# A change to a kernel

A Trainium2 kernel in raw Bass. Each change is traced through the code before it is run; then its result is given, and at the end why.

## The inputs

The reference program's inputs, by name, type and shape:

~~~text
x: float32 [32, 64, 512]
ctx_4096: float32 [32, 64, 512]
mask_1x1xSxS2_ff0: float32 [1, 1, 64, 64]
g_xattn: float32 [1]
g_ffn: float32 [1]
L0_xattn_Wq: float32 [4096, 512]
L0_xattn_Wk: float32 [1024, 512]
L0_xattn_Wv: float32 [1024, 512]
L0_xattn_Wo: float32 [512, 4096]
L0_xattn_q_norm_w: float32 [128]
L0_xattn_k_norm_w: float32 [128]
L0_ffn_gate_w: float32 [16, 512]
L0_ffn_w_gate_up: float32 [16, 256, 512]
L0_ffn_w_down: float32 [16, 512, 128]
L0_ffn_shared_w_gate_up: float32 [1024, 512]
L0_ffn_shared_w_down: float32 [512, 512]
~~~

## The kernel

This version passes the check below. Parts that the changes do not touch are left out, as marked.

~~~python
from contextlib import ExitStack
import numpy as np
import concourse.bass as bass
from concourse import mybir
F32 = mybir.dt.float32
F32R = mybir.dt.float32r
BF16 = mybir.dt.bfloat16
I32 = mybir.dt.int32
U32 = mybir.dt.uint32
ALU = mybir.AluOpType
ACT = mybir.ActivationFunctionType
AX = mybir.AxisListType.X
P = 128
B, S, D = 32, 64, 512
T = B * S
KD = D // P
H, KVH, HD = 32, 8, 128
HG = H // KVH
NT = T // P
CT = 2 * P
NC = T // CT
CB = CT // S
STEPS = KVH * NC
E, EI = 16, 128
SI = 512
NB = (2 * T + E * (P - 1)) // P + 1
NBX = NB + 2
EPS = 1e-5
KV_PIECES = ((0, 1024), (1024, 2048), (2048, 4096), (4096, 6144), (6144, 8192))
def build(nc, x, ctxT, wk, wv, w_att, w_shd, mask, g_x, g_f, q_w, k_w, gate, w_gu, w_dn, out):
    kbuf = nc.dram_tensor("kbuf", [STEPS, P, CT], F32, kind="Internal").ap()
    vbuf = nc.dram_tensor("vbuf", [STEPS, P, CT], F32, kind="Internal").ap()
    h2buf = nc.dram_tensor("h2buf", [T, D], F32, kind="Internal").ap()
    ybuf = nc.dram_tensor("ybuf", [NB * P, D], F32, kind="Internal").ap()
    slotbuf = nc.dram_tensor("slotbuf", [NB * P, 1], I32, kind="Internal").ap()
    k_st = kbuf.rearrange("(g c) p (b t) -> c b p g t", g=KVH, b=2)
    v_st = vbuf.rearrange("(g c) p (b t) -> c b p g t", g=KVH, b=2)
    h2_t = h2buf.rearrange("(n p) d -> n p d", p=P)
    y_t = ybuf.rearrange("(n p) d -> n p d", p=P)
    with ExitStack() as ctx:
        def sb(name, shape, dt=F32, stack=ctx):
            return stack.enter_context(nc.sbuf_tensor(name, shape, dt))
        def sem(name):
            return ctx.enter_context(nc.semaphore(name))
# ... lines 45 to 60 left out
        acc = sb("acc", [P, NT, D])
        accf = acc[:].rearrange("p n d -> p (n d)")
        with ExitStack() as a:
            hT = sb("hT", [P, NC, 2, KD, CT], F32R, a)
        wgu = sb("wgu", [P, E, KD * 2 * EI])
        with ExitStack() as a:
            W = [[sb(f"w{p}{'hl'[q]}", [P, 4096], F32R, a) for q in range(2)] for p in range(2)]
# ... lines 68 to 120 left out
        rsr = sb("rsr", [P, NT])
        cw = sb("cw", [P, 2, NT])
        slf = sb("slf", [P, 2, NT])
        sli = sb("sli", [P, 2, NT], I32)
        nbk = sb("nbk", [P, E])
        endb = sb("endb", [P, E])
        stb = sb("stb", [P, E])
        ebf = sb("ebf", [1, NBX])
        ebi = sb("ebi", [1, NBX], I32)
        srow = sb("srow", [NB, P], I32)
        srowf = sb("srowf", [NB, P])
        icur = [sb(f"icur{q}", [P, 1], I32) for q in range(2)]
        st3 = sb("st3", [P, NT, 6])
        mv3 = sb("mv3", [P, NT, 2])
        ve3 = sb("ve3", [P, NT])
        rs3 = sb("rs3", [P, NT])
        graw = sb("graw", [P, KD * E])
        with ExitStack() as a:
            g_hl = sb("g_hl", [P, KD, P], F32R, a)
        with ExitStack() as a:
            xg = [sb(f"xg{q}", [P, D], F32, a) for q in range(2)]
        ra = sb("ra", [P, NT, E])
        rb = sb("rb", [P, NT, E])
        oh1 = sb("oh1", [P, NT, E])
        oh2 = sb("oh2", [P, NT, E])
        sgt = [sb(f"sgt{q}", [P, D]) for q in range(1)]
# ... lines 147 to 149 left out
        PS = [ctx.enter_context(nc.psum_tensor(f"ps{q}", [P, 512], F32)) for q in range(8)]
# ... lines 151 to 164 left out
            sem("q_done"), sem("q_copy"), sem("q_sq"), sem("ss_done"), sem("q_var"), sem("q_rt"))
        s_done, s_scaled, s_masked, s_max, s_sub, s_exp, s_sum, s_rcp, p_ready = (
            sem("s_done"), sem("s_scaled"), sem("s_masked"), sem("s_max"), sem("s_sub"), sem("s_exp"),
            sem("s_sum"), sem("s_rcp"), sem("p_ready"))
        sq_pool, sq_b1, sq_r, sq_b2, sq_b3, v_split, pT_hi = (
            sem("sq_pool"), sem("sq_b1"), sem("sq_r"), sem("sq_b2"), sem("sq_b3"), sem("v_split"), sem("pT_hi"))
        pT_done, pT_evac, pv_done, a_hi, a_lo, o_done, acc_done = (
            sem("pT_done"), sem("pT_evac"), sem("pv_done"), sem("a_hi"), sem("a_lo"), sem("o_done"),
            sem("acc_done"))
        x3_in, x1_done, st_done, mv_done, var3, rt3, h2_done, h2_stored, h2T_done, h2T_hi, h2T_lo = (
            [sem("x3_in0"), sem("x3_in1")], sem("x1_done"), sem("st_done"), sem("mv_done"), sem("var3"), sem("rt3"),
            sem("h2_done"), [sem(f"h2_stored{q}") for q in range(4)], sem("h2T_done"), sem("h2T_hi"), sem("h2T_lo"))
        shd_in, shd_hi, shd_lo = sem("shd_in"), sem("shd_hi"), sem("shd_lo")
        g_in, g_hi_ok, g_lo_ok, lg_done, lg_evac, lgt_done = (
            sem("g_in"), sem("g_hi_ok"), sem("g_lo_ok"), sem("lg_done"), sem("lg_evac"), sem("lgt_done"))
        tri_ok, rank_out = sem("tri_ok"), sem("rank_out")
        rt_sub, rt_exp, rt_dve, rank_in, rank_done, slot_ok = (
            sem("rt_sub"), sem("rt_exp"), sem("rt_dve"), sem("rank_in"), sem("rank_done"), sem("slot_ok"))
        zero_st, scat, srow_in, srow_f, srowT, sidx_ok = (
            sem("zero_st"), sem("scat"), sem("srow_in"), sem("srow_f"), sem("srowT"),
            sem("sidx_ok"))
# ... lines 186 to 188 left out
        wgu_in, wdn_in = sem("wgu_in"), sem("wdn_in")
# ... lines 190 to 198 left out
        def _(sp):
# ... lines 200 to 238 left out
            sp.dma_start(graw[:], gate).then_inc(g_in, 16)
            def next_loads(i, x_tiles=None):
                sp.wait_ge(s_done, i + 1)
                sp.dma_start(kt[:].rearrange("p b t -> p (b t)"), kbuf[i + 1]).then_inc(kt_in, 16)
                sp.wait_ge(v_split, 2 * i + 2)
                sp.dma_start(vt[:].rearrange("p b t -> p (b t)"), vbuf[i + 1]).then_inc(vt_in, 16)
                if x_tiles is not None:
                    x_tiles()
                sp.wait_ge(w_hi, i + 8)
                sp.wait_ge(w_lo, i + 8)
                sp.dma_start(wraw[:], w_att[i + NC]).then_inc(wr_in, 16)
            with sp.Fori(0, STEPS - NC) as i:
                next_loads(i)
            next_loads(STEPS - NC)
            sp.dma_start(xt3[0][:], x[0]).then_inc(x3_in[0], 16)
            sp.dma_start(xt3[1][:], x[1]).then_inc(x3_in[1], 16)
            next_loads(STEPS - NC + 1)
            with sp.Fori(0, NC - 3) as t:
                def x_tiles():
                    for q in range(2):
                        sp.wait_ge(x1_done, 2 * t + 1 + q)
                        sp.dma_start(xt3[q][:], x[2 * t + 2 + q]).then_inc(x3_in[q], 16)
                next_loads(t + STEPS - NC + 2, x_tiles)
            sp.wait_ge(w_hi, STEPS + 7)
            sp.wait_ge(w_lo, STEPS + 7)
            sp.dma_start(wraw[:], w_att[STEPS - 1 + NC]).then_inc(wr_in, 16)
            sp.wait_ge(pT_done, STEPS)
            sp.dma_start(draw[:], w_shd).then_inc(shd_in, 16)
            sp.dma_start(slotbuf.rearrange("(p b) o -> p (b o)", p=P), zi[:]).then_inc(zero_st, 16)
            for n in range(2 * (NC - 2), NT):
                sp.wait_ge(x1_done, n - 1)
                sp.dma_start(xt3[n % 2][:], x[n]).then_inc(x3_in[n % 2], 16)
            with sp.Fori(0, NT // 4) as m:
                for q in range(4):
                    sp.wait_ge(h2_done, 4 * m + q + 1)
                    sp.dma_start(h2_t[4 * m + q], h2[q][:]).then_inc(h2_stored[q], 16)
            for q in range(4):
                sp.wait_ge(h2_stored[q], 16 * (NT // 4) + 16)
            sp.wait_ge(shd_lo, 1)
            sp.wait_ge(slot_ok, 1)
            sp.dma_start(wdn[:], w_dn.rearrange("e p n -> p e n")).then_inc(wdn_in, 16)
            def load_gate_up(c):
                sp.wait_ge(gu_done, 8 * c + 8)
                sp.dma_start(wgu[:, bass.ds(4 * c, 4), :],
                             w_gu[bass.ds(4 * c, 4)].rearrange("e p n -> p e n")).then_inc(wgu_in, 16)
            with sp.Fori(0, 3) as c:
                load_gate_up(c)
# ... lines 286 to 289 left out
                for q in range(2):
                    b = 2 * bb + q
                    sp.wait_ge(ye_ok, b + 3)
                    sp.dma_start(y_t[b], ye[q][:]).then_inc(y_st[q], 16)
            with sp.Fori(0, NT) as n:
                sp.wait_ge(add2, n + 1)
                sp.dma_start(out[n], acc[:, n, :]).then_inc(out_st, 16)
            sp.wait_ge(out_st, 16 * NT)
            sp.wait_ge(wdn_in, 16)
        @block.gpsimd
        def _(pool):
            pool.memset(mhalf[:], -0.5).then_inc(pool_const, 1)
            pool.memset(ident[:], 0.0).then_inc(ident_ok, 1)
            pool.wait_ge(ident_ok, 1)
            pool.affine_select(out=ident[:], in_=ident[:], compare_op=ALU.not_equal, fill=1.0, base=0,
                               pattern=[[-1, P]], channel_multiplier=1).then_inc(ident_ok, 1)
            pool.memset(zi[:], 0).then_inc(pool_const, 1)
            pool.memset(sidx[:], 0).then_inc(pool_const, 1)
            pool.memset(ones[:], 1.0).then_inc(pool_const, 1)
# ... lines 309 to 313 left out
            pool.iota(iota_e[:], pattern=[[1, E]], base=0, channel_multiplier=0,
                      allow_small_or_imprecise_dtypes=True).then_inc(pool_const, 1)
            pool.iota(iota_b[:], pattern=[[1, NBX]], base=0, channel_multiplier=0,
                      allow_small_or_imprecise_dtypes=True).then_inc(pool_const, 1)
            pool.iota(tok[:], pattern=[[P, NT]], base=0, channel_multiplier=1).then_inc(pool_const, 1)
            pool.wait_ge(pool_const, 10)
# ... lines 320 to 334 left out
            def split_squares(j):
                flat = lambda t: t.rearrange("p b h s -> p (b h s)")
                part = [flat(sqb[:, z, 0]) for z in range(3)]
                pool.wait_ge(q_sq, 2 * j + 1)
                pool.wait_ge(sq_b1, 2 * j + 1)
                pool.tensor_tensor(flat(sq[:, 0]), flat(sq[:, 0]), part[0], ALU.subtract).then_inc(sq_pool, 1)
                pool.wait_ge(sq_pool, 3 * j + 1)
                pool.sem_inc(pool_mark, 1)
                pool.tensor_copy(part[1], flat(sq[:, 0])).then_inc(sq_pool, 1)
                pool.wait_ge(sq_pool, 3 * j + 2)
                pool.tensor_tensor(part[2], flat(sq[:, 0]), part[1], ALU.subtract).then_inc(sq_pool, 1)
            def inverse_root(j):
                pool.wait_ge(q_var, j + 1)
                pool.tensor_tensor(qr[:], qv[:], mhalf[:, 0:8], ALU.pow).then_inc(q_rt, 1)
# ... lines 349 to 357 left out
            for z in range(2):
                ts = slice(z * 8, z * 8 + 8)
                pool.wait_ge(var3, z + 1)
                pool.tensor_tensor(rs3[:, ts], ve3[:, ts], mhalf[:, 0:8], ALU.pow).then_inc(rt3, 1)
            pool.wait_ge(shd_hi, 1)
            pool.wait_ge(o_done, 2 * STEPS + 1)
# ... lines 364 to 390 left out
        def pv_view(bp, b2):
            return PS[4 + b2][:, bp * 256:(bp + 1) * 256].rearrange("p (h s) -> p h s", s=S)
        def split_product(pe, dst, l_hi, l_lo, r_hi, r_lo, first, last):
            pe.matmul(dst, l_hi, r_lo, start=first, stop=False)
            pe.matmul(dst, l_lo, r_hi, start=False, stop=False)
            return pe.matmul(dst, l_hi, r_hi, start=False, stop=last)
        @block.tensor
        def _(pe):
# ... lines 399 to 402 left out
            def kv_half(j, cp, tt):
                for k in range(KD):
                    if j == 0 and k % 2 == 0:
                        pe.wait_ge(kvw_lo, k // 2 + 1)
                    w = slice((j % 2) * 2048 + k * 512, (j % 2) * 2048 + (k + 1) * 512)
                    ts = slice(tt * P, (tt + 1) * P)
                    mm = split_product(pe, PS[j][:], c_hi[cp][:, k, ts], c_lo[cp][:, k, ts],
                                       W[j // 2][0][:, w], W[j // 2][1][:, w], k == 0, k == KD - 1)
                return mm
# ... lines 412 to 438 left out
            def q_head(hp, h, chunk, w):
                for k in range(KD):
                    c0 = k * 512 + (2 * hp + h) * P
                    hc = [hT[:, bass.ds(chunk, 1), x_, k, :].rearrange("p a t -> p (a t)") for x_ in range(2)]
                    mm = split_product(pe, PS[hp][:, h * CT:(h + 1) * CT], w[0][:, c0:c0 + P],
                                       w[1][:, c0:c0 + P], hc[0], hc[1], k == 0, k == KD - 1)
                return mm
            def scores(j):
                pe.wait_ge(q_copy, 2 * j + 2)
                pe.wait_ge(kt_in, 16 * j + 16)
                for hp in range(2):
                    for b in range(CB):
                        for h in range(2):
                            mm = pe.matmul(PS[3][h * S:(h + 1) * S, (CB * hp + b) * S:(CB * hp + b + 1) * S],
                                           qs[:, hp, b, h], kt[:, b, :], start=True, stop=True)
                mm.then_inc(s_done, 1)
            def q_sums(j):
                pe.wait_ge(sq_pool, 3 * j + 3)
                pe.wait_ge(sq_b1, 2 * j + 2)
                pe.wait_ge(sq_b2, j + 1)
                pe.wait_ge(sq_b3, j + 1)
                for hp in range(2):
                    for b in range(CB):
                        for z in range(3):
                            mm = pe.matmul(PS[2][:, CB * hp + b:CB * hp + b + 1],
                                           sqb[:, z, hp, b].rearrange("p h s -> p (h s)"), onec[:],
                                           start=(z == 0), stop=(z == 2))
                mm.then_inc(ss_done, 1)
            def project_out(bp, w_o, heads):
                for h in heads:
                    c0 = 2048 + h * 512
                    lh, ll = (t[:, bp, h].rearrange("p b s -> p (b s)") for t in (ah, al))
                    mm = split_product(pe, PS[6 + bp][:], lh, ll, w_o[0][:, c0:c0 + 512],
                                       w_o[1][:, c0:c0 + 512], h == 0, h == HG - 1)
                if heads[-1] == HG - 1:
                    mm.then_inc(o_done, 1)
            def transpose_probs(i):
                for m in range(4):
                    if m % 2 == 0:
                        pe.wait_ge(p_ready, 2 * i + 1 + m // 2)
                    src = pb[:, CB * (m // 2) + 2 * (m % 2):CB * (m // 2) + 2 * (m % 2) + 2, :]
                    mm = pe.transpose(PS[2 + m % 2][:, m // 2 * P:(m // 2 + 1) * P], src.rearrange("p b s -> p (b s)"), ident[:])
                mm.then_inc(pT_done, 1)
# ... lines 482 to 522 left out
            q_sums(0)
            def group(i0, p, last=False):
                step(i0, 1, W[p], W[p], W[1 - p], None, i0 + 8)
                with pe.Fori(0, NC - 2) as t:
                    step(i0 + 1 + t, t + 2, W[p], W[p], W[p], None, i0 + 8)
                if not last:
                    step(i0 + NC - 1, 0, W[1 - p], W[p], W[p], i0 + 12, i0 + 8)
# ... lines 530 to 541 left out
            pe.wait_ge(a_lo, 4 * STEPS + 2)
            pe.wait_ge(acc_done, 2 * STEPS)
            project_out(0, W[1], (0, 1, 2, 3))
            pe.wait_ge(a_hi, 4 * STEPS + 4)
            pe.wait_ge(a_lo, 4 * STEPS + 4)
            pe.wait_ge(acc_done, 2 * STEPS + 1)
            project_out(1, W[1], (0, 1, 2, 3))
            pe.wait_ge(g_lo_ok, 1)
            def transpose_h2(n):
                pe.wait_ge(h2_done, n + 1)
                if n >= 4:
                    pe.wait_ge(h2T_lo, n - 3)
                for k in range(KD):
                    mm = pe.transpose(PS[n % 4][:, k * P:(k + 1) * P], h2[n % 4][:, k * P:(k + 1) * P], ident[:])
                mm.then_inc(h2T_done, 1)
            for n in range(4):
                transpose_h2(n)
            for c in range(4):
                if c < 3:
                    for n in range(4 * c + 4, 4 * c + 8):
                        transpose_h2(n)
                pe.wait_ge(h2T_hi, 4 * c + 4)
                pe.wait_ge(h2T_lo, 4 * c + 4)
                if c == 2:
                    pe.wait_ge(acc_done, 2 * STEPS + 3)
# ... lines 567 to 571 left out
            def gate_up(c, it, halves=(0, 1)):
                if halves[0] == 0:
                    pe.wait_ge(act_f, 4 * c + it + 1)
                for u in halves:
                    for k in range(KD):
                        c0 = k * 2 * SI + u * SI + it * P
                        mm = split_product(pe, PS[2 * (it % 2) + u][:], W[0][0][:, c0:c0 + P],
                                           W[0][1][:, c0:c0 + P], hT[:, bass.ds(2 * c, 2), 0, k, :],
                                           hT[:, bass.ds(2 * c, 2), 1, k, :], k == 0, k == KD - 1)
                    mm.then_inc(gu_done, 1)
            def down(c, it):
                pe.wait_ge(act_lo, 4 * c + it + 1)
                for tl in range(4):
                    if it == 0:
                        pe.wait_ge(sh_done, 4 * c + tl + 1)
                    c0 = it * 512
                    mm = split_product(pe, PS[4 + tl][:], W[1][1][:, c0 + tl * P:c0 + (tl + 1) * P],
                                       W[1][1][:, 2048 + c0 + tl * P:2048 + c0 + (tl + 1) * P],
                                       W[1][0][:, c0:c0 + 512], W[1][0][:, 2048 + c0:2048 + c0 + 512],
                                       it == 0, it == 3)
                    if it == 3:
                        mm.then_inc(dn_done, 1)
            def shared(c):
                for it in range(3):
                    gate_up(c, it)
                down(c, 0)
                gate_up(c, 3)
                for it in range(1, 4):
                    down(c, it)
# ... lines 601 to 632 left out
            def expert_T(b, q):
                pe.wait_ge(xg_in[q], 8 * (b - q) + 16)
                for k in range(KD):
                    mm = pe.transpose(PS[q][:, k * P:(k + 1) * P], xg[q][:, k * P:(k + 1) * P], ident[:])
                mm.then_inc(xgT_done, 1)
            def expert_gate_up(b, q, e, ks):
                for k in ks:
                    mm = pe.matmul(PS[2 + q][:, 0:2 * EI], xgT[q][:, k, :],
                                   wgu[:, bass.ds(e, 1), k * 2 * EI:(k + 1) * 2 * EI].rearrange("p a n -> p (a n)"),
                                   start=(k == 0), stop=(k == KD - 1))
                if ks[-1] == KD - 1:
                    mm.then_inc(eg_done, 1)
            def expert_of(b):
                return pe.value_load(ebi[0:1, bass.ds(b, 1)], min_val=0, max_val=E - 1)
            def expert_down(b, q):
                e = expert_of(b)
                pe.wait_ge(eT_evac, b + 1)
                pe.wait_ge(ye_ok, b + 1)
                pe.matmul(PS[5 + q][:], acteT[:], wdn[:, bass.ds(e, 1), :].rearrange("p a n -> p (a n)"),
                          start=True, stop=True).then_inc(ed_done, 1)
            pe.wait_ge(wdn_in, 16)
            pe.wait_ge(wgu_in, 64)
            pe.wait_ge(act_lo, 16)
            expert_T(0, 0)
            expert_T(1, 1)
            pe.wait_ge(xgT_evac, 1)
            expert_gate_up(0, 0, expert_of(0), range(KD))
            with pe.Fori(0, NB // 2) as m:
                for q in range(2):
                    b = 2 * m + q
                    expert_T(b + 2, q)
                    e = expert_of(b + 1)
                    pe.wait_ge(xgT_evac, b + 2)
                    expert_gate_up(b + 1, 1 - q, e, (0, 1))
                    pe.wait_ge(e_act, b + 1)
                    pe.transpose(PS[4][:, 0:P], acte[:], ident[:]).then_inc(eT_done, 1)
                    expert_gate_up(b + 1, 1 - q, e, (2, 3))
                    expert_down(b, q)
            pe.wait_ge(ye_ok, NB + 2)
            pe.wait_ge(eT_evac, NB)
            pe.wait_ge(sidx_ok, 1)
# ... lines 674 to 676 left out
        def _(act):
# ... lines 678 to 680 left out
            act.wait_ge(ctx_in, 16)
            act.copy(c_hi[0][:], craw[:]).then_inc(ctx_hi, 1)
            for z, (c0, c1) in enumerate(KV_PIECES):
                act.wait_ge(kvw_in[z], 16)
                act.copy(W[c0 // 4096][0][:, c0 % 4096:c0 % 4096 + c1 - c0], accf[:, c0:c1]).then_inc(kvw_hi, 1)
            act.wait_ge(setup_in, 96)
            act.activation(tg[:], gcol[:], ACT.Tanh).then_inc(const_act, 1)
            act.wait_ge(const_dve, 1)
            with act.Fori(0, NC // 2) as m:
                for cp in range(2):
                    for tt in range(2):
                        c = 2 * m + cp
                        n = 4 * m + 2 * cp + tt
                        if tt == 1:
                            act.wait_ge(ctx_in, 16 * c + 32)
                            act.copy(c_hi[1 - cp][:], craw[:]).then_inc(ctx_hi, 1)
                        for j in range(2):
                            act.wait_ge(k_done, 2 * n + 1 + j)
# ... lines 699 to 701 left out
                        for j in range(2):
                            act.wait_ge(v_done, 2 * n + 1 + j)
                            act.copy(vo[:, j * 512:(j + 1) * 512], PS[2 + j][:]).then_inc(v_evac, 1)
                        act.wait_ge(hT_done, n + 1)
                        act.copy(hT[:, bass.ds(c, 1), 0, :, tt * P:(tt + 1) * P].rearrange("p a k t -> p (a k) t"),
# ... lines 707 to 713 left out
            for s in range(8):
                act.copy(W[0][0][:, s * 512:(s + 1) * 512], accf[:, s * 512:(s + 1) * 512]).then_inc(w_hi, 1)
            act.wait_ge(v_stored, 16 * NT + 16)
            act.wait_ge(k_stored, 16 * NT + 16)
            act.wait_ge(w_lo, 8)
            act.wait_ge(g_in, 16)
            act.wait_ge(const_dve, 2)
            act.copy(g_hl[:, :, 0:E], graw[:].rearrange("p (k e) -> p k e", k=KD)).then_inc(g_hi_ok, 1)
            q_view = lambda hp: PS[hp][:].rearrange("p (h b s) -> p b h s", h=2, b=CB)
            def q_out(hp, j):
                act.wait_ge(q_done, 2 * j + 1 + hp)
                act.copy(qs[:, hp], q_view(hp)).then_inc(q_copy, 1)
            def squares(hp, j):
                act.wait_ge(ss_done, j + 1)
                act.activation(sq[:, hp], q_view(hp), ACT.Square).then_inc(q_sq, 1)
                act.activation(sqb[:, 0, hp], q_view(hp), ACT.Square).then_inc(sq_b1, 1)
            def squares_2(j):
                act.wait_ge(sq_r, j + 1)
                act.copy(sqb[:, 1, 1], sq[:, 1]).then_inc(sq_b2, 1)
            def exps(j):
                for hp in range(2):
                    act.wait_ge(s_sub, 2 * j + 1 + hp)
                    act.activation(pb[:, CB * hp:CB * hp + CB, :], pb[:, CB * hp:CB * hp + CB, :], ACT.Exp).then_inc(
                        s_exp, 1)
# ... lines 738 to 742 left out
            def probs_hi(i):
                act.wait_ge(pT_done, i + 1)
                for bp in range(2):
                    act.copy(pt[0][:, bp, :], PS[2 + bp][:, 0:HG * S]).then_inc(pT_hi, 1)
            def a_hi_tile(i, bp):
                if bp == 1:
                    act.wait_ge(o_done, 2 * i + 1)
                    act.wait_ge(a_lo, 4 * i + 6)
                for b2 in range(2):
                    act.wait_ge(pv_done, 2 * i + 3 + b2)
                    act.copy(ah[:, bp, :, b2, :], pv_view(bp, b2)).then_inc(a_hi, 1)
            def split_slice(i, w, sl):
                act.wait_ge(wr_in, 16 * i + 16)
                act.copy(w[0][:, bass.ds(sl * 512, 512)] if not isinstance(sl, int) else
                         w[0][:, sl * 512:(sl + 1) * 512], wraw[:]).then_inc(w_hi, 1)
            def act_step(i, w, sl):
                act.wait_ge(s_done, i + 1)
                q_out(0, i + 1)
                squares(0, i + 1)
                probs_hi(i)
                q_out(1, i + 1)
                squares(1, i + 1)
                a_hi_tile(i, 0)
                squares_2(i + 1)
                a_hi_tile(i, 1)
                split_slice(i, w, sl)
                exps(i + 1)
# ... lines 770 to 775 left out
                i0 = STEPS - 2 * NC + NC * p
                with act.Fori(0, NC - p) as t:
                    act_step(i0 + t, W[1 - p], t)
            probs_hi(STEPS - 1)
            a_hi_tile(STEPS - 1, 0)
            a_hi_tile(STEPS - 1, 1)
            split_slice(STEPS - 1, W[0], NC - 1)
            act.wait_ge(shd_in, 16)
            act.copy(W[1][0][:, 0:2048], draw[:]).then_inc(shd_hi, 1)
            with act.Fori(0, NT // 4) as m:
                for q in range(4):
                    act.wait_ge(h2T_done, 4 * m + q + 1)
                    act.copy(hT[:, bass.ds(2 * m + q // 2, 1), 0, :, (q % 2) * P:(q % 2 + 1) * P].rearrange(
                        "p a k t -> p (a k) t"), PS[q][:].rearrange("p (k t) -> p k t", k=KD)).then_inc(h2T_hi, 1)
            for c in range(4):
                act.wait_ge(lg_done, c + 1)
                act.copy(lgT[:, c * 512:(c + 1) * 512], PS[4 + c][0:E, :]).then_inc(lg_evac, 1)
                act.copy(lgT2[:, c * 512:(c + 1) * 512], PS[4 + c][2 * E:3 * E, :]).then_inc(lg_evac, 1)
            def silu_split(c, first=False):
                for it in range(4):
                    act.wait_ge(gu_done, 8 * c + 2 * it + 1)
                    act.wait_ge(act_f, 4 * c + it + 2)
                    act.activation(sgt[0][:], PS[2 * (it % 2)][:], ACT.Silu).then_inc(sil, 1)
                    if first and it == 0:
                        act.wait_ge(rt_sub, 1)
                        act.activation(rb[:], ra[:], ACT.Exp).then_inc(rt_exp, 1)
                    act.wait_ge(act_f, 4 * c + it + 3)
                    act.copy(W[1][1][:, it * 512:(it + 1) * 512], aft[0][:]).then_inc(act_hi, 1)
            silu_split(0, first=True)
            with act.Fori(1, 4) as c:
                silu_split(c)
            def xT_out(b, q):
                act.wait_ge(xgT_done, b + 3)
                act.copy(xgT[q][:].rearrange("p k t -> p (k t)"), PS[q][:]).then_inc(xgT_evac, 1)
            def silu(b, q):
                act.wait_ge(eg_done, b + 1)
                act.activation(sge[:], PS[2 + q][:, 0:EI], ACT.Silu).then_inc(e_sil, 1)
# ... lines 813 to 823 left out
        def _(dve):
# ... lines 825 to 837 left out
            dve.wait_ge(setup_in, 96)
            dve.tensor_tensor(wqk[:], qkw[:, 0:1], qkw[:, 1:2], ALU.mult).then_inc(const_dve, 1)
            with dve.Fori(0, NC // 2) as m:
                for cp in range(2):
                    for tt in range(2):
# ... lines 843 to 849 left out
                        dve.wait_ge(ln_mv, n + 1)
                        dve.tensor_scalar(ve1[:], mv1[:, 1:2], EPS, None, ALU.add).then_inc(ln_var, 1)
                        if tt == 1:
                            dve.wait_ge(ctx_hi, c + 2)
# ... lines 854 to 856 left out
                        dve.tensor_scalar(h1[:], xt[tt][:], mv1[:, 0:1], rs1[:, 0:1], ALU.subtract,
                                          ALU.mult).then_inc(h_done, 1)
                        dve.wait_ge(k_sq, 2 * n + 2)
                        dve.tensor_reduce(kss[:], ksq[:].rearrange("p j g d -> p (j g) d"), AX,
# ... lines 861 to 879 left out
            def squares_rest(j):
                dve.wait_ge(sq_b1, 2 * j + 2)
                dve.wait_ge(q_sq, 2 * j + 2)
                dve.tensor_tensor(sq[:, 1], sq[:, 1], sqb[:, 0, 1], ALU.subtract).then_inc(sq_r, 1)
            def squares_last(j):
                dve.wait_ge(sq_r, j + 1)
                dve.wait_ge(sq_b2, j + 1)
                dve.tensor_tensor(sqb[:, 2, 1], sq[:, 1], sqb[:, 1, 1], ALU.subtract).then_inc(sq_b3, 1)
            def add_out(count, bp, tile):
                dve.wait_ge(o_done, count)
                dst = accf[:, bass.ds(tile * D, D)] if not isinstance(tile, int) else \
                    accf[:, tile * D:(tile + 1) * D]
                dve.tensor_tensor(dst, PS[6 + bp][:], dst, ALU.add).then_inc(acc_done, 1)
            def a_rest(i, bp):
                for b2 in range(2):
                    dve.wait_ge(a_hi, 4 * i + 5 + 2 * bp + b2)
                    dve.tensor_tensor(al[:, bp, :, b2, :], pv_view(bp, b2), ah[:, bp, :, b2, :],
                                      ALU.subtract).then_inc(a_lo, 1)
            def softmax(j, *meanwhile):
# ... lines 899 to 924 left out
                for hp in range(2):
                    dve.tensor_tensor(half(pb, hp), half(pb, hp), half_row(rc, hp), ALU.mult).then_inc(p_ready, 1)
            def probs_lo(i):
                for bp in range(2):
                    dve.wait_ge(pT_hi, 2 * i + 1 + bp)
                    dve.tensor_tensor(pt[1][:, bp, :], PS[2 + bp][:, 0:HG * S], pt[0][:, bp, :],
                                      ALU.subtract).then_inc(pT_evac, 1)
            def slice_lo(i, w, sl):
                dve.wait_ge(w_hi, i + 9)
                ws = bass.ds(sl * 512, 512) if not isinstance(sl, int) else slice(sl * 512, (sl + 1) * 512)
                dve.tensor_tensor(w[1][:, ws], wraw[:], w[0][:, ws], ALU.subtract).then_inc(w_lo, 1)
            def residual(n, b):
                row = acc[:, n, :] if isinstance(n, int) else acc[:, bass.ds(n, 1), :].rearrange("p a d -> p (a d)")
                st = st3[:, n, :] if isinstance(n, int) else st3[:, bass.ds(n, 1), :].rearrange("p a d -> p (a d)")
                dve.wait_ge(x3_in[b], 8 * (n - b) + 16)
                dve.scalar_tensor_tensor(out=row, in0=row, scalar=tg[:, 0:1], in1=xt3[b][:],
                                         op0=ALU.mult, op1=ALU.add).then_inc(x1_done, 1)
                dve.wait_ge(x1_done, n + 1)
                dve.bn_stats(st, row).then_inc(st_done, 1)
            def dve_step(i, w, sl, tile, tile_before, complete=(None, None)):
                probs_lo(i)
                if complete[0] is not None:
# ... lines 947 to 952 left out
                def while_root():
                    add_out(2 * i + 1, 1, tile_before)
                    a_rest(i, 1)
# ... lines 956 to 970 left out
            def group(i0, p):
                dve_step(i0, W[1 - p], 0, 0, NT - 1)
                with dve.Fori(0, NC - 2) as t:
                    dve_step(i0 + 1 + t, W[1 - p], t + 1, 2 * t + 2, 2 * t + 1)
                dve_step(i0 + NC - 1, W[1 - p], NC - 1, NT - 2, NT - 3)
# ... lines 976 to 985 left out
            def statistics(z):
                for n in range(8 * z, 8 * z + 8):
                    dve.wait_ge(st_done, n + 1)
                    dve.bn_aggr(mv3[:, n, :], st3[:, n, :]).then_inc(mv_done, 1)
                dve.wait_ge(mv_done, 8 * z + 8)
                dve.tensor_scalar(ve3[:, 8 * z:8 * z + 8], mv3[:, 8 * z:8 * z + 8, 1], EPS, None,
                                  ALU.add).then_inc(var3, 1)
            def normalise(n):
                dve.wait_ge(rt3, n // 8 + 1)
                dve.wait_ge(h2_stored[n % 4], 16 * (n // 4) + 16)
                dve.tensor_scalar(h2[n % 4][:], acc[:, n, :], mv3[:, n, 0:1], rs3[:, n:n + 1], ALU.subtract,
                                  ALU.mult).then_inc(h2_done, 1)
            def h2T_rest(n):
                dve.wait_ge(h2T_hi, n + 1)
                part = [hT[:, n // 2, x_, :, (n % 2) * P:(n % 2 + 1) * P] for x_ in range(2)]
                dve.tensor_tensor(part[1], PS[n % 4][:].rearrange("p (k t) -> p k t", k=KD), part[0],
                                  ALU.subtract).then_inc(h2T_lo, 1)
            i = STEPS - 1
            add_out(2 * i + 1, 1, 13)
            probs_lo(i)
            statistics(0)
            a_rest(i, 0)
            a_rest(i, 1)
            residual(11, 1)
            residual(12, 0)
            for n in range(4):
                normalise(n)
            dve.wait_ge(acc_done, 2 * i + 3)
            residual(13, 1)
            slice_lo(i, W[0], NC - 1)
            add_out(2 * i + 2, 0, 14)
            dve.wait_ge(acc_done, 2 * i + 4)
            residual(14, 0)
            add_out(2 * i + 3, 1, 15)
            for n in range(4):
                h2T_rest(n)
                normalise(n + 4)
            dve.wait_ge(acc_done, 2 * i + 5)
            residual(15, 1)
            statistics(1)
            for n in range(4, NT):
                h2T_rest(n)
                if n + 4 < NT:
                    normalise(n + 4)
            def shared_in(c, it):
                dve.wait_ge(sil, 4 * c + it + 1)
                dve.wait_ge(gu_done, 8 * c + 2 * it + 2)
                if not (isinstance(c, int) and c == 0 and it == 0):
                    dve.wait_ge(act_lo, 4 * c + it)
                dve.tensor_tensor(aft[0][:], PS[2 * (it % 2) + 1][:], sgt[0][:], ALU.mult).then_inc(act_f, 1)
                dve.wait_ge(act_f, 4 * c + it + 3)
                dve.wait_ge(act_hi, 4 * c + it + 1)
                dve.tensor_tensor(W[1][1][:, 2048 + it * 512:2048 + (it + 1) * 512], aft[0][:],
                                  W[1][1][:, it * 512:(it + 1) * 512], ALU.subtract).then_inc(act_lo, 1)
            def shared_out(c):
                for tl in range(4):
                    dve.wait_ge(dn_done, 4 * c + tl + 1)
                    n = 4 * c + tl
                    dst = accf[:, n * D:(n + 1) * D] if isinstance(n, int) else accf[:, bass.ds(n * D, D)]
                    dve.scalar_tensor_tensor(out=dst, in0=PS[4 + tl][:], scalar=tg[:, 1:2], in1=dst,
                                             op0=ALU.mult, op1=ALU.add).then_inc(sh_done, 1)
            def shared(c):
                for it in range(4):
                    shared_in(c, it)
                shared_out(c)
            links = [0]
            def link(ins):
                links[0] += 1
                ins.then_inc(rt_dve, 1)
                dve.wait_ge(rt_dve, links[0])
# ... lines 1056 to 1068 left out
            for n in range(NT):
                dve.max(m8[:, n, :], rb[:, n, :]).then_inc(mv_done, 1)
            for n in range(NT):
                dve.wait_ge(mv_done, NT + n + 1)
                dve.max_index(i8[:, n, :], m8[:, n, :], rb[:, n, :]).then_inc(st_done, 1)
            shared_in(0, 0)
            link(dve.tensor_tensor(rsm[:], m8[:, :, 0], m8[:, :, 1], ALU.add))
# ... lines 1076 to 1078 left out
            link(dve.tensor_scalar(cw[:], cw[:], tg[:, 1:2], None, ALU.mult))
            dve.wait_ge(st_done, 2 * NT)
            for s, oh in enumerate((oh1, oh2)):
                link(dve.tensor_copy(slf[:, s, :], i8[:, :, s]))
                link(dve.tensor_tensor(oh[:], over_n(iota_e[:]), over_e(slf[:, s, :]), ALU.is_equal))
            dve.tensor_tensor(rab[:], oh1[:], oh2[:], ALU.add).then_inc(rank_in, 1)
            shared_in(0, 1)
            dve.wait_ge(rank_done, 1)
            dve.tensor_copy(ra[:].rearrange("p n e -> p (n e)"), PS[5][:, 0:NT * E]).then_inc(rank_out, 1)
            dve.tensor_scalar(stb[:], PS[6][:, 0:E], 1.0 / P, None, ALU.mult).then_inc(rank_out, 1)
            shared_in(0, 2)
            dve.wait_ge(rank_out, 2)
# ... lines 1091 to 1097 left out
            for s, oh in enumerate((oh1, oh2)):
                link(dve.tensor_tensor(rb[:], oh[:], ra[:], ALU.mult))
                link(dve.tensor_reduce(slf[:, s, :], rb[:], AX, ALU.add))
            ebt = lgT[0:1, 0:NBX * E].rearrange("p (b e) -> p b e", e=E)
            link(dve.tensor_tensor(ebt, endb[0:1, :].unsqueeze(1).to_broadcast([1, NBX, E]),
                                   iota_b[0:1, :].unsqueeze(2).to_broadcast([1, NBX, E]), ALU.is_le))
            link(dve.tensor_reduce(ebf[:], ebt, AX, ALU.add))
            link(dve.tensor_scalar(ebf[:], ebf[:], float(E - 1), None, ALU.min))
            link(dve.tensor_copy(ebi[:], ebf[:]))
            dve.tensor_copy(sli[:], slf[:]).then_inc(slot_ok, 1)
            shared_out(0)
            with dve.Fori(1, 3) as c:
                shared(c)
            dve.wait_ge(srow_in, 16)
            dve.tensor_copy(srowf[:], srow[:]).then_inc(srow_f, 1)
            shared_in(3, 0)
            dve.wait_ge(srowT, 1)
            dve.tensor_copy(sidx[:, 0:NB], PS[7][:, 0:NB]).then_inc(sidx_ok, 1)
            for it in range(1, 4):
                shared_in(3, it)
            def gated(b, q):
                dve.wait_ge(e_sil, b + 1)
                dve.tensor_tensor(acte[:], PS[2 + q][:, EI:2 * EI], sge[:], ALU.mult).then_inc(e_act, 1)
            gated(0, 0)
            with dve.Fori(0, NB // 2) as m:
# ... lines 1123 to 1130 left out
            def combine(m):
                for q in range(4):
# ... lines 1133 to 1137 left out
                    dve.scalar_tensor_tensor(out=row, in0=y1[q][:], scalar=w[0], in1=row,
                                             op0=ALU.mult, op1=ALU.add).then_inc(add1, 1)
                    dve.wait_ge(add1, n + 1)
                    dve.wait_ge(y2_in[q], 16 * m + 16)
                    dve.scalar_tensor_tensor(out=row, in0=y2[q][:], scalar=w[1], in1=row,
                                             op0=ALU.mult, op1=ALU.add).then_inc(add2, 1)
            combine(0)
            shared_out(3)
# ... lines 1146 to 1148 left out
def kernel(**inputs):
# ... lines 1150 to 1154 left out
    def by_k(w):
        return w.reshape(w.shape[0], KD, P).transpose(2, 1, 0)
    def halves(w):
        return pt(by_k(w).reshape(P, KD, 2, 512).transpose(0, 2, 1, 3).reshape(P, 4096))
# ... lines 1159 to 1180 left out
    aps = {k: nc.dram_tensor(f"in_{k}", v.shape, mybir.dt.from_np(v.dtype), kind="ExternalInput").ap()
           for k, v in arrays.items()}
    out = nc.dram_tensor("out_0", (NT, P, D), F32, kind="ExternalOutput").ap()
# ... lines 1184 to 1187 left out
~~~

## The check

Each version is built for the chip and then run in the instruction-level simulator with its race detector on. The run must end, and the outputs must be finite and agree with the reference within bounds. A version can fail by a data race, a semaphore race, a deadlock, NaN or inf, wrong values, a read of memory that it has not written, or a refusal by the build. The simulator fills memory that was never written with NaN and refuses most reads of bytes that still belong to an earlier tile.

## Change 1, to the kernel above

~~~diff
--- before.py
+++ after.py
@@ -127,6 +127,7 @@
         stb = sb("stb", [P, E])
         ebf = sb("ebf", [1, NBX])
         ebi = sb("ebi", [1, NBX], I32)
+        ebw = sb("ebw", [1, NBX], I32)
         srow = sb("srow", [NB, P], I32)
         srowf = sb("srowf", [NB, P])
         icur = [sb(f"icur{q}", [P, 1], I32) for q in range(2)]
@@ -134,6 +135,7 @@
         mv3 = sb("mv3", [P, NT, 2])
         ve3 = sb("ve3", [P, NT])
         rs3 = sb("rs3", [P, NT])
+        nb3 = sb("nb3", [P, NT])
         graw = sb("graw", [P, KD * E])
         with ExitStack() as a:
             g_hl = sb("g_hl", [P, KD, P], F32R, a)
@@ -171,9 +173,9 @@
         pT_done, pT_evac, pv_done, a_hi, a_lo, o_done, acc_done = (
             sem("pT_done"), sem("pT_evac"), sem("pv_done"), sem("a_hi"), sem("a_lo"), sem("o_done"),
             sem("acc_done"))
-        x3_in, x1_done, st_done, mv_done, var3, rt3, h2_done, h2_stored, h2T_done, h2T_hi, h2T_lo = (
+        x3_in, x1_done, st_done, mv_done, var3, rt3, nb_ok, h2_done, h2_act, h2_stored, h2T_done, h2T_hi, h2T_lo = (
             [sem("x3_in0"), sem("x3_in1")], sem("x1_done"), sem("st_done"), sem("mv_done"), sem("var3"), sem("rt3"),
-            sem("h2_done"), [sem(f"h2_stored{q}") for q in range(4)], sem("h2T_done"), sem("h2T_hi"), sem("h2T_lo"))
+            sem("nb_ok"), sem("h2_done"), sem("h2_act"), [sem(f"h2_stored{q}") for q in range(4)], sem("h2T_done"), sem("h2T_hi"), sem("h2T_lo"))
         shd_in, shd_hi, shd_lo = sem("shd_in"), sem("shd_hi"), sem("shd_lo")
         g_in, g_hi_ok, g_lo_ok, lg_done, lg_evac, lgt_done = (
             sem("g_in"), sem("g_hi_ok"), sem("g_lo_ok"), sem("lg_done"), sem("lg_evac"), sem("lgt_done"))
@@ -268,10 +270,13 @@
             for n in range(2 * (NC - 2), NT):
                 sp.wait_ge(x1_done, n - 1)
                 sp.dma_start(xt3[n % 2][:], x[n]).then_inc(x3_in[n % 2], 16)
-            with sp.Fori(0, NT // 4) as m:
+            for q in range(4):
+                sp.wait_ge(h2_done, q + 1)
+                sp.dma_start(h2_t[q], h2[q][:]).then_inc(h2_stored[q], 16)
+            with sp.Fori(0, NT // 4 - 1) as m:
                 for q in range(4):
-                    sp.wait_ge(h2_done, 4 * m + q + 1)
-                    sp.dma_start(h2_t[4 * m + q], h2[q][:]).then_inc(h2_stored[q], 16)
+                    sp.wait_ge(h2_act, 4 * m + q + 1)
+                    sp.dma_start(h2_t[4 * m + q + 4], h2[q][:]).then_inc(h2_stored[q], 16)
             for q in range(4):
                 sp.wait_ge(h2_stored[q], 16 * (NT // 4) + 16)
             sp.wait_ge(shd_lo, 1)
@@ -296,6 +301,7 @@
                 sp.dma_start(out[n], acc[:, n, :]).then_inc(out_st, 16)
             sp.wait_ge(out_st, 16 * NT)
             sp.wait_ge(wdn_in, 16)
+            sp.wait_ge(wgu_in, 64)
         @block.gpsimd
         def _(pool):
             pool.memset(mhalf[:], -0.5).then_inc(pool_const, 1)
@@ -548,8 +554,10 @@
             project_out(1, W[1], (0, 1, 2, 3))
             pe.wait_ge(g_lo_ok, 1)
             def transpose_h2(n):
-                pe.wait_ge(h2_done, n + 1)
-                if n >= 4:
+                if n < 4:
+                    pe.wait_ge(h2_done, n + 1)
+                else:
+                    pe.wait_ge(h2_act, n - 3)
                     pe.wait_ge(h2T_lo, n - 3)
                 for k in range(KD):
                     mm = pe.transpose(PS[n % 4][:, k * P:(k + 1) * P], h2[n % 4][:, k * P:(k + 1) * P], ident[:])
@@ -642,8 +650,12 @@
                                    start=(k == 0), stop=(k == KD - 1))
                 if ks[-1] == KD - 1:
                     mm.then_inc(eg_done, 1)
-            def expert_of(b):
-                return pe.value_load(ebi[0:1, bass.ds(b, 1)], min_val=0, max_val=E - 1)
+            def expert_of(b, first_use=False):
+                e = pe.value_load(ebi[0:1, bass.ds(b, 1)], min_val=0, max_val=E - 1)
+                if first_use:
+                    loads = pe.value_load(ebw[0:1, bass.ds(b, 1)], min_val=48, max_val=64)
+                    pe.wait_ge(wgu_in, loads)
+                return e
             def expert_down(b, q):
                 e = expert_of(b)
                 pe.wait_ge(eT_evac, b + 1)
@@ -651,17 +663,17 @@
                 pe.matmul(PS[5 + q][:], acteT[:], wdn[:, bass.ds(e, 1), :].rearrange("p a n -> p (a n)"),
                           start=True, stop=True).then_inc(ed_done, 1)
             pe.wait_ge(wdn_in, 16)
-            pe.wait_ge(wgu_in, 64)
+            pe.wait_ge(wgu_in, 48)
             pe.wait_ge(act_lo, 16)
             expert_T(0, 0)
             expert_T(1, 1)
             pe.wait_ge(xgT_evac, 1)
-            expert_gate_up(0, 0, expert_of(0), range(KD))
+            expert_gate_up(0, 0, expert_of(0, first_use=True), range(KD))
             with pe.Fori(0, NB // 2) as m:
                 for q in range(2):
                     b = 2 * m + q
                     expert_T(b + 2, q)
-                    e = expert_of(b + 1)
+                    e = expert_of(b + 1, first_use=True)
                     pe.wait_ge(xgT_evac, b + 2)
                     expert_gate_up(b + 1, 1 - q, e, (0, 1))
                     pe.wait_ge(e_act, b + 1)
@@ -782,11 +794,16 @@
             split_slice(STEPS - 1, W[0], NC - 1)
             act.wait_ge(shd_in, 16)
             act.copy(W[1][0][:, 0:2048], draw[:]).then_inc(shd_hi, 1)
-            with act.Fori(0, NT // 4) as m:
-                for q in range(4):
-                    act.wait_ge(h2T_done, 4 * m + q + 1)
-                    act.copy(hT[:, bass.ds(2 * m + q // 2, 1), 0, :, (q % 2) * P:(q % 2 + 1) * P].rearrange(
-                        "p a k t -> p (a k) t"), PS[q][:].rearrange("p (k t) -> p k t", k=KD)).then_inc(h2T_hi, 1)
+            for n in range(NT):
+                act.wait_ge(h2T_done, n + 1)
+                act.copy(hT[:, n // 2, 0, :, (n % 2) * P:(n % 2 + 1) * P],
+                         PS[n % 4][:].rearrange("p (k t) -> p k t", k=KD)).then_inc(h2T_hi, 1)
+                if n + 4 < NT:
+                    act.wait_ge(nb_ok, (n + 4) // 8 + 1)
+                    act.wait_ge(rt3, (n + 4) // 8 + 1)
+                    act.wait_ge(h2_stored[n % 4], 16 * (n // 4) + 32)
+                    act.activation(h2[n % 4][:], acc[:, n + 4, :], ACT.Identity, bias=nb3[:, n + 4:n + 5],
+                                   scale=rs3[:, n + 4:n + 5]).then_inc(h2_act, 1)
             for c in range(4):
                 act.wait_ge(lg_done, c + 1)
                 act.copy(lgT[:, c * 512:(c + 1) * 512], PS[4 + c][0:E, :]).then_inc(lg_evac, 1)
@@ -992,9 +1009,13 @@
                                   ALU.add).then_inc(var3, 1)
             def normalise(n):
                 dve.wait_ge(rt3, n // 8 + 1)
-                dve.wait_ge(h2_stored[n % 4], 16 * (n // 4) + 16)
                 dve.tensor_scalar(h2[n % 4][:], acc[:, n, :], mv3[:, n, 0:1], rs3[:, n:n + 1], ALU.subtract,
                                   ALU.mult).then_inc(h2_done, 1)
+            def shift(z):
+                ts = slice(8 * z, 8 * z + 8)
+                dve.wait_ge(rt3, z + 1)
+                dve.scalar_tensor_tensor(out=nb3[:, ts], in0=mv3[:, ts, 0], scalar=-1.0, in1=rs3[:, ts],
+                                         op0=ALU.mult, op1=ALU.mult).then_inc(nb_ok, 1)
             def h2T_rest(n):
                 dve.wait_ge(h2T_hi, n + 1)
                 part = [hT[:, n // 2, x_, :, (n % 2) * P:(n % 2 + 1) * P] for x_ in range(2)]
@@ -1010,6 +1031,7 @@
             residual(12, 0)
             for n in range(4):
                 normalise(n)
+            shift(0)
             dve.wait_ge(acc_done, 2 * i + 3)
             residual(13, 1)
             slice_lo(i, W[0], NC - 1)
@@ -1019,14 +1041,13 @@
             add_out(2 * i + 3, 1, 15)
             for n in range(4):
                 h2T_rest(n)
-                normalise(n + 4)
             dve.wait_ge(acc_done, 2 * i + 5)
             residual(15, 1)
             statistics(1)
             for n in range(4, NT):
+                if n == 5:
+                    shift(1)
                 h2T_rest(n)
-                if n + 4 < NT:
-                    normalise(n + 4)
             def shared_in(c, it):
                 dve.wait_ge(sil, 4 * c + it + 1)
                 dve.wait_ge(gu_done, 8 * c + 2 * it + 2)
@@ -1104,6 +1125,9 @@
             link(dve.tensor_reduce(ebf[:], ebt, AX, ALU.add))
             link(dve.tensor_scalar(ebf[:], ebf[:], float(E - 1), None, ALU.min))
             link(dve.tensor_copy(ebi[:], ebf[:]))
+            link(dve.tensor_scalar(ebf[:], ebf[:], float(3 * E // 4), 16.0, ALU.is_ge, ALU.mult))
+            link(dve.tensor_scalar(ebf[:], ebf[:], 48.0, None, ALU.add))
+            link(dve.tensor_copy(ebw[:], ebf[:]))
             dve.tensor_copy(sli[:], slf[:]).then_inc(slot_ok, 1)
             shared_out(0)
             with dve.Fori(1, 3) as c:
~~~

### Trace

1. Hunks, in order.
 - SBUF: new `ebw` [1, NBX] I32 and `nb3` [P, NT] F32.
 - Semaphores: new `nb_ok` and `h2_act`.
 - SP: the h2 stores become four static ones on `h2_done`, then a 3-trip loop on `h2_act`. A final `wait_ge(wgu_in, 64)` is added.
 - PE `transpose_h2`: waits on `h2_done` for n<4, otherwise on `h2_act`.
 - PE `expert_of`: `first_use` loads `ebw` and waits on `wgu_in` for that value. The wait before the experts drops from 64 to 48.
 - ACT: the h2T loop is unrolled over n=0..15, and ACT writes `h2` tiles 4..15 with Identity.
 - DVE: `normalise` stays for n<4 and loses its `h2_stored` wait. `shift(z)` writes `nb3`. `normalise(n + 4)` is removed in two places.
 - DVE: three linked ops build `ebw` from `ebf`.

2. Growth is NBX*4 bytes plus 64 bytes per partition. NB = (4096+1920)... corrected: E*(P-1) = 16*127 = 2032, (4096+2032)//128 = 47, so NB = 48 and NBX = 50. The growth is 200 + 64 bytes, and the total cannot be formed from the printed lines.

3. Is `h2` arithmetic still right? `nb3 = (mv3[...,0] * -1) * rs3`, and ACT computes `rs3*acc + nb3`, which equals `(acc - mean)*rs`. The Trainium skill's ScalarE page gives `func(scale * in + bias)` with [128,1] pointer operands allowed for both. All operands are in SBUF. `nb3` columns 0..7 come from `shift(0)` and 8..15 from `shift(1)`. Tiles 4..7 wait `nb_ok` 1 and tiles 8..15 wait 2, since (n+4)//8+1 is 1 at n=3 and 2 at n=4. Legal, and written before it is read.

4. Can ACT read `acc` or `mv3`-derived data too early? `shift(1)` waits `rt3` 2, which comes from Pool after `var3` 2, after `mv_done` 16, after `st_done` 16, and each of those follows `x1_done`. ACT's `nb_ok` 2 therefore covers `acc` row 15. For tile 4 the same chain with 1 and 8 covers rows 0..7. The later overwrite of `acc` in `shared_out` waits `dn_done`, from PE after `transpose_h2` has waited for `h2_act` 12. Closed.

5. Do the store counts agree? The old `normalise(0)` waited `h2_stored[0]` >= 16 before any store, and SP's total is 16*4+16 = 80, so an initial 16 exists in lines left out.
 - First store of slot 0: 32. ACT at n=0 writes tile 4 after `16*0 + 32` = 32.
 - n=4 (tile 8): 48. n=8 (tile 12): 64.
 - The fourth store gives 80, which SP waits for.
 Each slot has one store in flight, because the next needs `h2_act` for the tile ACT writes after that wait. SP's m=2, q=3 waits `h2_act` 12 and stores `h2_t[15]`. Good.

6. Does dropping the wait for 16 on tiles 0..3 expose an earlier owner of `h2`? The initial increment stands in lines left out. No printed DMA touches `h2` before these stores, so printed lines show no conflict.

7. PE against ACT on `h2` and PSUM. ACT overwrites `h2[n%4]` only after `h2T_done` n+1, so the transposes of tile n have read it. PE's tile 4 goes into PS[0] after `h2_act` 1 and `h2T_lo` 1. `h2_act` 1 follows ACT's copy of PS[0] on its strict FIFO queue, and `h2T_lo` 1 itself waited `h2T_hi` 1. Both readers are done. Tile 15 waits `h2_act` 12 and `h2T_lo` 12. Closed.

8. Is there a cycle?
 - First trips: ACT n=0 needs `nb_ok` 1, issued by DVE before `h2T_rest(0)`. It also needs store 0; SP reaches that after `x1_done` 14, from `residual(13)`, which DVE runs before any `h2T_rest`.
 - Middle: ACT n=4 copies first, making `h2T_hi` 5, then waits `nb_ok` 2. DVE runs `h2T_rest(4)` on that count and then `shift(1)` at n=5. `rt3` 2 needs `statistics(1)`, issued before the n=4 trip. No cycle.
 - Last: ACT n=11 writes tile 15; n=12..15 only copy.
 ACT does not wait on `lg_done` until the loop is over, while PE may be at c=0 with `lg_done` already raised. Free.

9. Is `ebw` right? `ebf` is clamped to 15 and `ebi` is copied under `link`, so the overwrite is ordered. `is_ge 12` times 16 gives 0 or 16; plus 48 gives 48 or 64. Experts 12..15 belong to load c=3 (`bass.ds(4 * c, 4)`). The copy into `ebw` is linked before `slot_ok`; SP waits `slot_ok` before the `wdn` DMA, and PE waits `wdn_in` 16 before loading. The largest index at a first use is b+1 = 48, below 50. The range 48..64 holds.

10. Which increments can meet `pe.wait_ge(wgu_in, 48)`? `load_gate_up(c)` waits only `gu_done` 8c+8 and raises `wgu_in` by 16. c=0,1,2 are in the printed loop. The fourth load that the total of 64 needs is issued in SP lines left out (286 to 289), after c=2 in the body's form at `gu_done` >= 32. Is load 3 ordered after load 2 has landed? `gu_done` comes from PE's `gate_up`, which waits on `act_f` and never on `wgu_in`, so at 32 no printed line says loads 0..2 have completed. The first printed `wgu_in` wait on SP is the new last line. By contrast the old PE wait for 64 needed all four loads.

11. Does PE keep load 3 back until its own wait for 48 is passed? No: `gate_up(3, 3)` raises `gu_done` to 32, and PE then goes on to `wait_ge(wgu_in, 48)`. Nothing in SP's path waits for an event after the 48. So by the printed lines loads 2 and 3 can be in flight together on one semaphore. The skill's DMA page says that each engine posts its +1 independently, that completion is not FIFO per issuing engine, and that two in-flight DMAs sharing one semaphore let the earlier count be filled by the later one's engines. For example, 16+16+10 from loads 0..2 plus 6 from load 3 gives 48 with part of `wgu[:, 8:12]` missing.

12. Does a later wait repair it? `pe.wait_ge(wgu_in, loads)` with loads=48 for an expert below 12 is the same ambiguous threshold. Only 64 is unambiguous, and it is reached first at expert 12. Experts 0..11, expert 8 of load 2 among them, read `wgu` on the 48. The matching data hazard, load 2's write against PE's read, follows from the same wait.

13. Do the added end wait and other users matter? SP's wait for 64 is a total and is sound. PE's register wait adds value loads per block; nothing printed limits them.

14. Weighing. The h2 handover to ACT closes through `nb_ok`, `rt3` and `h2_stored`, and `ebw` is correct. The standing fault is the partial count of 48 on a semaphore that load 3 also raises, unless a left-out SP line orders load 3 behind 48. It is a matter of which increments meet the wait, so a detector is expected to name the semaphore before wrong data shows. The forecast is a semaphore race on `wgu_in`.

Verdict before the run: it fails with a semaphore race (chance of passing: 24 in 100).

### Result

The version passed the check.

## Why change 1 passed

A near version deadlocked:

~~~text
DeadlockException: Deadlock detected!
simulate(): machine quiescent with 17 timeline(s) still parked — deadlock:
  core 0 I-3521: parked on SemWait { wait: SyncWait { sync_type: semaphore, id: 181, ant_name: Some("h2_act"), wait_mode: sem_ge_imm, wait_value: Some(5), wait_reg: None }, receive_overhead_ns: 12 }
  core 0 I-5013: parked on SemWait { wait: SyncWait { sync_type: semaphore, id: 179, ant_name: Some("nb_ok"), wait_mode: sem_ge_imm, wait_value: Some(2), wait_reg: None }, receive_overhead_ns: 4 }
[cut]
~~~

From that version to this one:

~~~diff
--- before.py
+++ after.py
@@ -652,7 +652,9 @@
                     mm.then_inc(eg_done, 1)
             def expert_of(b, first_use=False):
+                e = pe.value_load(ebi[0:1, bass.ds(b, 1)], min_val=0, max_val=E - 1)
                 if first_use:
-                    pe.wait_ge(wgu_in, pe.value_load(ebw[0:1, bass.ds(b, 1)], min_val=48, max_val=64))
-                return pe.value_load(ebi[0:1, bass.ds(b, 1)], min_val=0, max_val=E - 1)
+                    loads = pe.value_load(ebw[0:1, bass.ds(b, 1)], min_val=48, max_val=64)
+                    pe.wait_ge(wgu_in, loads)
+                return e
             def expert_down(b, q):
                 e = expert_of(b)
@@ -1044,5 +1046,5 @@
             statistics(1)
             for n in range(4, NT):
-                if n == 6:
+                if n == 5:
                     shift(1)
                 h2T_rest(n)
~~~

The handover of `h2` to ACT is the tightest printed place. For tile 8, ACT at n=4 first copies, raising `h2T_hi` to 5, then waits `act.wait_ge(nb_ok, (n + 4) // 8 + 1)`, which is 2. Only `shift(1)` raises `nb_ok` to 2. With `if n == 5:` DVE needs just `h2T_hi` 5, in `h2T_rest(4)`, before it runs `shift(1)`, so ACT goes on.

With `if n == 6:`, `h2T_rest(5)` came first and waited `h2T_hi` 6. ACT raises that only at n=5, behind its own n=4 wait. The message fits: I-5013 is parked on `nb_ok` 2. I-3521, parked on `h2_act` 5, is likely PE's `transpose_h2(8)`, since n-3 is 5 and `wait_reg` is None. DVE's parked wait is not in the uncut part. The rule comes from the code: in-order queues must not wait on each other in a ring. The reordered `value_load` lines play no visible part in this message.

The split wait on `wgu_in` (48, then 48 or 64) drew no report. The printed lines do not show how the fourth load is ordered against the 48, so why it is clean is not pinned. On a chip this is not run; the Trainium skill's DMA page warns that later loads sharing a semaphore can fill an earlier count.

The trace in hindsight. Steps 10 and 11 went beyond the printed lines. Step 10 took the fourth load, which is not printed, to be "in the body's form at `gu_done` >= 32", and step 11 stated "Nothing in SP's path waits for an event after the 48". The printed code supports only `with sp.Fori(0, 3) as c:`, three loads, with `gu_done` waits. It does not print the fourth load or its wait. The sentence in step 11 is also false as written: `sp.wait_ge(ye_ok, b + 3)` is a later SP wait on expert work. Step 12 built on the same assumption. Step 14 named the unknown, yet still ranked the race as the standing fault; the printed lines justified only an open question.

The skill's rule on a shared semaphore was quoted correctly, but it needs both loads in flight, which was not established. Step 8 was right: it placed `h2T_rest(4)` before `shift(1)` and found no cycle. Step 5's counts of 32, 48, 64 and 80 also hold.

To carry over. When a producer moves to another in-order queue, find for each new count every wait its producer passes first, and check that the waiter's own later increments do not feed any of them. When a total wait on a shared DMA semaphore becomes a partial one, treat the race as found only once the later load's issue point is printed and nothing ahead of it, directly or through other engines, orders that load behind the partial wait or after the earlier loads have landed.
